# A change to a kernel

A Trainium2 kernel in raw Bass. Each change is traced through the code before it is run; then its result is given, and at the end why.

## The inputs

The reference program's inputs, by name, type and shape:

~~~text
x: float32 [625, 256]
src: int32 [20625]
dst: int32 [20625]
edge_weight: float32 [20625]
L0_gnn_W1: float32 [256, 256]
L0_gnn_b1: float32 [256]
L0_gnn_g1: float32 [256]
L0_gnn_be1: float32 [256]
L0_gnn_W2: float32 [256, 256]
L0_gnn_b2: float32 [256]
L0_gnn_g2: float32 [256]
L0_gnn_be2: float32 [256]
L0_gnn_eps: float32 [1]
L0_mix_Wqkv: float32 [768, 256]
L0_mix_bqkv: float32 [768]
L0_mix_Wproj: float32 [256, 256]
L0_mix_bproj: float32 [256]
L0_mix_temperature: float32 [1, 8, 1, 1]
L0_ffn_gate_w: float32 [256, 8]
L0_ffn_gate_b: float32 [8]
L0_ffn_W1: float32 [8, 256, 512]
L0_ffn_b1: float32 [8, 512]
L0_ffn_W2: float32 [8, 512, 256]
L0_ffn_b2: float32 [8, 256]
~~~

## The kernel

This version passes the check below. Parts that the changes do not touch are left out, as marked.

~~~python
from contextlib import ExitStack
import concourse.bass as bass
from concourse import mybir
F32 = mybir.dt.float32
BF16 = mybir.dt.bfloat16
F16 = mybir.dt.float16
I32 = mybir.dt.int32
ALU = mybir.AluOpType
ACT = mybir.ActivationFunctionType
AX = mybir.AxisListType
RMAX = bass.bass_isa.ReduceOp.max
N = 625
H, D = 8, 32
D1 = D + 1
VP = 3 * D1
C = 256
NT, R = 5, 125
KC = C // 128
HALF = 313
NP = 2 * HALF
PW = 628
E = 20625
NX, HID = 8, 512
MC = HID // 128
XTILES = (2 * N - NX) // 128 + NX
XTILES_MIN = -(-2 * N // 128)
EXPERT = KC * HID + MC * C
LN_EPS = 1e-5
FAR = 3e38
GROUP = 7
GROUPS = 3
TILES_REG = GROUP * GROUPS
REGIONS = H
TILES = TILES_REG * REGIONS
REAL_TILES = -(-E // 128)
STEP = 81
WIN = 18
BEFORE = 6
KEYS = WIN * NT
TILE_OFF = [(j * 128 * N) // E for j in range(TILES_REG)]
REG_NODES = TILE_OFF[-1] + WIN
REG_COLS = REG_NODES * NT
AW = STEP * (REGIONS - 1) + REG_NODES
COL = {n: i for i, n in enumerate(["gb1", "gb1_", "gg1", "gg1_", "gbe1", "gbe1_",
                                   "gb2", "gb2_", "gg2", "gg2_", "gbe2", "gbe2_"])}
COL_FB1 = 12
COLS = COL_FB1 + NX * MC
ROW_BQKV, ROW_BPROJ, ROW_GB, ROW_TEMP, ROW_EPS = 0, 768, 1024, 1032, 1040
ROWS = 1041
CST_ID, CST_IOTA, CST_KEY = 0, 128, 256
CST_RANK = CST_KEY + TILES
CST_DST = CST_RANK + NX
CST_TRI = CST_DST + N
CST_THR = CST_TRI + 128
CST_LT = CST_THR + NT
CST_G = CST_LT + NX * NX
CST_ROW = CST_G + XTILES
CST_EMPTY = CST_ROW + 2 * NT
CSTS = CST_EMPTY + XTILES
SCALE2 = float(D) ** 0.5
SCALE = float(D) ** 0.25
SHIFT = SCALE2
REST = 2.0 * (float(D) - 0.5 * SCALE2 * SCALE2)
def graph_layer(nc, x, esrc, edst, ew, cst, cols, rows, wqkvT, wprojT, gw1, gw2, gatew, fw1, fw2, fb2, out):
    with ExitStack() as ctx:
        def sb(name, shape, dt=F32):
            return ctx.enter_context(nc.sbuf_tensor(name, shape, dt))
        def sem(name):
            return ctx.enter_context(nc.semaphore(name))
        ps = ctx.enter_context(nc.psum_tensor("ps", [128, 8, 512], F32))
        ps16 = ps[:, :, :].bitcast(F16)
        TS = R + 1
# ... lines 73 to 75 left out
        rows_sb = sb("rows_sb", [128, ROWS])
        src_i = sb("src_i", [128, TILES], I32)
        dst_i = sb("dst_i", [128, TILES], I32)
        w_sb = sb("w_sb", [128, TILES])
        wqkv_sb = sb("wqkv_sb", [128, KC, 3 * C])
        wproj_sb = sb("wproj_sb", [128, KC, C])
# ... lines 82 to 86 left out
        W_WORK = 2 * EXPERT
        W_OH = W_WORK + 2 * NT * PW
# ... lines 89 to 100 left out
        zeros = sb("zeros", [128, 512], BF16)
        srcf = sb("srcf", [128, TILES])
        dstf = sb("dstf", [128, TILES])
        chunk = sb("chunk", [128, TILES])
        srow = sb("srow", [128, TILES])
        key = sb("key", [128, TILES])
        out_lo = sb("out_lo", [128, TILES])
        out_win = sb("out_win", [128, TILES])
        w_out = sb("w_out", [128, TILES])
        any_p = sb("any_p", [128, 1])
        any_all = sb("any_all", [128, 1])
# ... lines 112 to 117 left out
        A = A_space[0:R, 0:NT * AW].rearrange("p (c n) -> p c n", c=NT)
        full_dst = oh_key[:, 0:1].rearrange("p g q k -> p (g q k)")
        full_src = sb("full_src", [128, R])
        in_chunk = sb("in_chunk", [128, TILES])
        qk = sb("qk", [R, NT, 2 * C])
        v1 = sb("v1", [R, NT, H, D1])
# ... lines 124 to 137 left out
        P = work[0:R, :].bitcast(F16).rearrange("p (s k j n) -> p s k j n", s=2, k=NT, j=2)
# ... lines 139 to 174 left out
        before = sb("before", [R, NX, NX])
# ... lines 176 to 226 left out
        region_ps, region_added = sem("region_ps"), sem("region_added")
        full_ready, full_used, full_ps, full_added = (sem(n) for n in ("full_ready", "full_used", "full_ps", "full_added"))
        adj_zeroed, adj_ready, chunk_set = sem("adj_zeroed"), sem("adj_ready"), sem("chunk_set")
        scores_ready, squares_ready, parts_ready, pv_done, rest_added, head_step, y_ready, yT_ps, yT_ready = (
# ... lines 231 to 246 left out
        x2n_rows = nc.dram_tensor("x2n_rows", (N, C), F32, kind="Internal").ap()
        y_pairs = nc.dram_tensor("y_pairs", (2 * N + XTILES * 128, C), F32, kind="Internal").ap()
        MIX = (2, 3, 6, 7, 4)
        BIAS = ((4, 0), (4, C), (6, 0), (6, C), (7, 0))
        block = ctx.enter_context(nc.Block())
        @block.sync
        def _(sp):
            for t in range(NT):
                sp.dma_start(x_sb[:, t, :], x[t * R:(t + 1) * R, :]).then_inc(x_in[t], 16)
                if t == 1:
                    sp.dma_start(cst_sb[:, 0:CST_KEY], cst[:, 0:CST_KEY]).then_inc(ident_in, 16)
            sp.dma_start(wqkv_sb[:, :, :], wqkvT.rearrange("(k p) n -> p k n", p=128)).then_inc(wqkv_in, 16)
            sp.dma_start(rows_sb[:, :], rows.partition_broadcast(128)).then_inc(rows_in, 16)
            sp.dma_start(src_i[:, :], esrc[:, :]).then_inc(edges_in, 16)
            sp.dma_start(dst_i[:, :], edst[:, :]).then_inc(edges_in, 16)
            sp.dma_start(w_sb[:, :], ew[:, :]).then_inc(edges_in, 16)
            sp.dma_start(cst_sb[:, CST_KEY:CSTS], cst[:, CST_KEY:CSTS]).then_inc(cst_in, 16)
            sp.dma_start(cols_sb[:, :], cols[:, :]).then_inc(cols_in, 16)
            for dst, src in ((wproj_sb, wprojT), (gw1_sb, gw1), (gw2_sb, gw2), (gatew_sb, gatew)):
                sp.dma_start(dst[:, :, :], src.rearrange("(k p) n -> p k n", p=128)).then_inc(wsmall_in, 16)
            sp.dma_start(fb2_sb[:, :], fb2[:, :]).then_inc(wsmall_in, 16)
            def expert(e):
                sp.dma_start(arena[:, e * EXPERT:e * EXPERT + KC * HID].rearrange("p (k n) -> p k n", k=KC),
                             fw1[e].rearrange("(k p) n -> p k n", p=128)).then_inc(fw_in, 16)
                sp.dma_start(arena[:, e * EXPERT + KC * HID:(e + 1) * EXPERT].rearrange("p (k n) -> p k n", k=MC),
                             fw2[e].rearrange("(k p) n -> p k n", p=128)).then_inc(fw_in, 16)
# ... lines 273 to 297 left out
        def _(pool):
# ... lines 299 to 302 left out
            def then(ins):
                steps[0] += 1
                ins.then_inc(pool_step, 1)
                pool.wait_ge(pool_step, steps[0])
# ... lines 307 to 315 left out
            def rows_out(i, s):
                pool.wait_ge(head_step, i * 6 + (3 * s + 3))
                vr = vrest[:, bass.ds(i * (2 * D1) + s * D1, D)]
                nc.gpsimd.tensor_tensor(ysum[:, s, :, 0:D], ysum[:, s, :, 0:D],
                                        vr.unsqueeze(1).to_broadcast([R, NT, D]), ALU.add).then_inc(rest_added, 1)
                pool.wait_ge(rest_added, i * 2 + (s + 1))
                nc.gpsimd.tensor_tensor(y[:, :, bass.ds(i * (2 * D) + s * D, D)], ysum[:, s, :, 0:D],
                                        rden[:, s, :].unsqueeze(2).to_broadcast([R, NT, D]), ALU.mult).then_inc(y_ready, 1)
            def weigh_regions(i, rows):
                for n in range(2 * GROUPS):
                    g = n % GROUPS
                    pool.wait_ge(key_ready, i * (2 * GROUPS) + (n + 1))
                    pool.wait_ge(group_free, i * (2 * GROUPS) + (n + 1))
                    wt = w_sb[:, bass.ds(i * (2 * TILES_REG) + n * GROUP, GROUP)]
                    nc.gpsimd.tensor_tensor(oh_dst[:, g], oh_key[:, g], wt.unsqueeze(2).to_broadcast([128, GROUP, KEYS]),
                                            ALU.mult).then_inc(dst_ready, 1)
                    if g == 0 and rows is not None:
                        rows_out(rows, n // GROUPS)
# ... lines 334 to 348 left out
            def scatter(g):
                pool.wait_ge(y_copied, g + 2)
                nc.gpsimd.indirect_dma_start(
                    out=y_pairs[:, :], out_offset=bass.IndirectOffsetOnAxis(ap=dest_i[:, g:g + 1], axis=0),
                    in_=y_all[:, g * C:(g + 1) * C], in_offset=None).then_inc(y_scattered, 16)
            for g in range(XTILES):
                if g < XTILES_MIN:
                    scatter(g)
                else:
                    with pool.If(n_tiles > g):
                        scatter(g)
        t_lines = t_line[:, :, :].rearrange("p h j -> p (h j)")
        @block.scalar
        def _(act):
            def row_std(layer, t):
                act.wait_ge(ln_var, layer * NT + t + 1)
                nc.scalar.activation(std[0:R, t:t + 1], mv[0:R, t, 1:2], ACT.Sqrt, bias=eps_c[0:R, :]).then_inc(ln_std, 1)
# ... lines 366 to 407 left out
            def y_out():
                for t in range(NT):
                    act.wait_ge(yT_ps, t + 1)
                    nc.scalar.copy(yT[:, :, t * R:(t + 1) * R],
                                   ps[:, 2 + t % 2, 0:KC * R].rearrange("p (m r) -> p m r", m=KC)).then_inc(yT_ready, 1)
            def linear_out(layer):
                for a in range(2):
                    for m in range(KC):
                        act.wait_ge(lin_ps, (layer * 2 + a) * KC + m + 1)
                        if layer == 1 and a == 0 and m == 0:
                            act.wait_ge(bn_ready, 2)
                        b = cols_sb[:, (COL["gb1"] if layer == 0 else COL["gb2"]) + m:][:, 0:1]
                        nc.scalar.activation(hT[:, m, a * HALF:(a + 1) * HALF], ps[:, 4 * m + a, 0:HALF],
                                             ACT.Identity, bias=b).then_inc(lin_ready, 1)
            def bn_std(layer):
                act.wait_ge(bvar_ready, layer + 1)
                nc.scalar.activation(bstd[:, :], bmv[:, :, 1], ACT.Sqrt, bias=eps_c[:, :]).then_inc(bstd_ready, 1)
# ... lines 425 to 445 left out
            def gelu(g):
                e = act.value_load(meta_i[0:1, bass.ds(g, 1)], min_val=0, max_val=NX - 1)
                nc.scalar.activation(warm[:, 0:1], eps_c[:, :], ACT.Gelu).then_inc(warmed, 1)
                act.wait_ge(warmed, g + 1)
                act.wait_ge(h_turned, g + 1)
                for m in range(MC):
                    b = cols_sb[:, bass.ds(e * MC + (COL_FB1 + m), 1)]
                    nc.scalar.activation(hT_t[:, m, :], ps[:, 1, m * 128:(m + 1) * 128], ACT.Gelu,
                                         bias=b).then_inc(gelu_ready, 1)
# ... lines 455 to 458 left out
        def _(dve):
            steps = [0]
            def then(ins):
                steps[0] += 1
                ins.then_inc(dve_step, 1)
                dve.wait_ge(dve_step, steps[0])
            def mark(ins):
                steps[0] += 1
                ins.then_inc(dve_step, 1)
                return steps[0]
            def seen(step):
                dve.wait_ge(dve_step, step)
# ... lines 471 to 510 left out
            nc.vector.scalar_tensor_tensor(srow[:, :], chunk[:, :], -float(R), srcf[:, :], ALU.mult, ALU.add)
            then(nc.vector.scalar_tensor_tensor(key[:, :], dstf[:, :], float(NT), cst_sb[:, CST_KEY:CST_KEY + TILES],
                                                ALU.mult, ALU.add))
            then(nc.vector.tensor_tensor(key[:, :], key[:, :], chunk[:, :], ALU.add))
# ... lines 515 to 518 left out
            def group_tiles(i, s, g):
                return bass.ds(i * (2 * TILES_REG) + (s * GROUPS + g) * GROUP, GROUP)
            def key_rows(i, s, g):
                dve.wait_ge(group_free, i * (2 * GROUPS) + (s * GROUPS + g + 1))
                nc.vector.tensor_tensor(oh_key[:, g], iota[:, 0:KEYS].unsqueeze(1).to_broadcast([128, GROUP, KEYS]),
                                        key[:, group_tiles(i, s, g)].unsqueeze(2).to_broadcast([128, GROUP, KEYS]),
                                        ALU.is_equal).then_inc(key_ready, 1)
            def src_rows(i, s, g):
                nc.vector.tensor_tensor(oh_src[:, g], iota[:, 0:R].unsqueeze(1).to_broadcast([128, GROUP, R]),
                                        srow[:, group_tiles(i, s, g)].unsqueeze(2).to_broadcast([128, GROUP, R]),
                                        ALU.is_equal).then_inc(src_ready, 1)
            def one_hots_ahead():
                for g in range(GROUPS):
                    key_rows(0, 0, g)
                    src_rows(0, 0, g)
# ... lines 534 to 583 left out
            def add_region(i, r):
                dve.wait_ge(region_ps, i * 2 + (r + 1))
                dve.wait_ge(region_added, i * 2 + (r + 2))
                span = A[:, :, bass.ds(i * (2 * STEP) + r * STEP, REG_NODES)]
                nc.vector.tensor_tensor(span, span, ps[0:R, r, 0:REG_COLS].rearrange("p (d c) -> p c d", c=NT),
                                        ALU.add).then_inc(region_added, 1)
            def rows_sum(i, s):
                dve.wait_ge(pv_done, i * 2 + (s + 3))
                dve.wait_ge(y_ready, i * 2 + (s + 1))
                nc.vector.tensor_reduce(ysum[:, s], ps[0:R, 6 + s, 0:NT * VP].rearrange("p (t d j) -> p t d j", t=NT, j=3),
                                        AX.X, ALU.add).then_inc(head_step, 1)
            def rows_weight(i, s):
                dve.wait_ge(head_step, i * 6 + (3 * s + 1))
                nc.vector.tensor_tensor(rden[:, s, :], ysum[:, s, :, D],
                                        vrest[:, bass.ds(i * (2 * D1) + (s * D1 + D), 1)].to_broadcast([R, NT]),
                                        ALU.add).then_inc(head_step, 1)
            def rows_inverse(i, s):
                dve.wait_ge(head_step, i * 6 + (3 * s + 2))
                nc.vector.reciprocal(rden[:, s, :], rden[:, s, :]).then_inc(head_step, 1)
            def low(i, s, kt):
                u = s * NT + kt
                dve.wait_ge(squares_ready, i * (2 * NT) + (u + 1))
                nc.vector.tensor_tensor(P[:, s, kt, 1, 0:NP].rearrange("p (a n) -> p a n", a=2),
                                        ps[0:R, 2 + 2 * (u % 2):4 + 2 * (u % 2), 0:HALF],
                                        P[:, s, kt, 0, 0:NP].rearrange("p (a n) -> p a n", a=2),
                                        ALU.subtract).then_inc(parts_ready, 1)
            def head(prev, this, following):
                def at(where, step, *args):
                    if where is not None:
                        step(*where, *args)
# ... lines 614 to 638 left out
            with dve.If(anyf > 0):
                dve.sem_inc(full_used, 1)
                for c in range(NT):
# ... lines 642 to 645 left out
                    dve.wait_ge(chunk_set, 2 * c + 2)
                    with dve.Fori(0, TILES) as t:
                        dve.wait_ge(full_used, t + (c * TILES + 1))
                        nc.vector.tensor_scalar(full_dst[:, 0:N], cst_sb[:, CST_DST:CST_DST + N],
                                                dstf[:, bass.ds(t, 1)], None, ALU.is_equal)
# ... lines 651 to 654 left out
                    for a, n0, n1 in ((0, 0, HALF), (1, HALF, N)):
                        nc.vector.tensor_tensor(A[:, c, BEFORE + n0:BEFORE + n1], A[:, c, BEFORE + n0:BEFORE + n1],
                                                ps[0:R, a, 0:n1 - n0], ALU.add).then_inc(full_added, 1)
            dve.sem_inc(adj_ready, 1)
            low(last, 1, 4)
            def aggregate():
                for a in range(2):
                    for m in range(KC):
                        dve.wait_ge(agg_ps, a * KC + m + 1)
                        nc.vector.scalar_tensor_tensor(gT[:, m, a * HALF:(a + 1) * HALF],
                                                       xnT[:, m, a * HALF:(a + 1) * HALF], eps1[:, :],
                                                       ps[:, 4 * m + a, 0:HALF], ALU.mult, ALU.add).then_inc(agg_ready, 1)
# ... lines 667 to 694 left out
            def add_branches(t):
                dve.wait_ge(mix_ps, t + 1)
                nc.vector.tensor_tensor(acc[:, t, :], acc[:, t, :], ps[0:R, MIX[t], 0:C],
                                        ALU.add).then_inc(mix_added, 1)
            row_norm(acc, x2n, x2n_ready, 1, add_branches, lambda t: dve.wait_ge(mix_added, t + 1))
            def per_row(op_out, a, b, op):
                return nc.vector.tensor_tensor(op_out, a, b[:, :].unsqueeze(2).to_broadcast([R, NT, NX]), op)
# ... lines 702 to 731 left out
            def per_choice(dst, of_te):
                return nc.vector.tensor_tensor(dst[:, :, :, :].rearrange("p j t e -> p j (t e)"), tops_jt,
                                               of_te.unsqueeze(1).to_broadcast([R, 2, NT * NX]), ALU.mult)
# ... lines 735 to 759 left out
            places = mark(nc.vector.tensor_scalar(place_i[:, :], rank_i[:, :], 127, None, ALU.bitwise_and))
            seen(step)
            step = mark(nc.vector.tensor_tensor(base_of[:, :, :], tops_rows,
                                                base_e[:, :].unsqueeze(1).to_broadcast([R, 2 * NT, NX]), ALU.mult))
            seen(places)
            nc.vector.tensor_tensor(oh_place[:, :, :], iota[0:R, :].unsqueeze(1).to_broadcast([R, 2 * NT, 128]),
                                    place_i[:, :].unsqueeze(2).to_broadcast([R, 2 * NT, 128]), ALU.is_equal)
            seen(step)
            then(nc.vector.tensor_reduce(base_f[:, :], base_of[:, :, :], AX.X, ALU.add))
            then(nc.vector.tensor_tensor(tile_f[:, :], tile_i[:, :], base_f[:, :], ALU.add))
            then(nc.vector.tensor_tensor(oh_tile[:, :, :],
                                         iota[0:R, 0:XTILES].unsqueeze(1).to_broadcast([R, 2 * NT, XTILES]),
                                         tile_f[:, :].unsqueeze(2).to_broadcast([R, 2 * NT, XTILES]), ALU.is_equal))
            nc.vector.tensor_tensor(row_tile[:, :, :], oh_tile[:, :, :],
                                    cst_sb[0:R, CST_ROW:CST_ROW + 2 * NT].unsqueeze(2).to_broadcast([R, 2 * NT, XTILES]),
                                    ALU.mult).then_inc(place_ready, 1)
            then(nc.vector.tensor_tensor(end_e[:, :], base_e[:, :], tiles_e[:, :], ALU.add))
            then(nc.vector.tensor_tensor(past[:, :, :],
                                         cst_sb[0:R, CST_G:CST_G + XTILES].unsqueeze(2).to_broadcast([R, XTILES, NX]),
                                         end_e[:, :].unsqueeze(1).to_broadcast([R, XTILES, NX]), ALU.is_ge))
            nc.vector.tensor_reduce(meta[:, 0:XTILES], past[:, :, :], AX.X, ALU.add)
            then(nc.vector.tensor_copy(meta[:, XTILES:XTILES + 1], end_e[:, NX - 1:NX]))
            nc.vector.tensor_copy(meta_i[:, :], meta[:, :]).then_inc(meta_ready, 1)
            dve.wait_ge(slots_ps, 1)
            then(nc.vector.tensor_scalar(token_2[:, :], ps[:, 0, 0:XTILES], -1.0, 0.0, ALU.add, ALU.max))
            nc.vector.tensor_scalar(token_i[:, :], token_2[:, :], 1, None, ALU.logical_shift_right).then_inc(tokens_ready, 1)
            then(nc.vector.scalar_tensor_tensor(empty[:, :], ps[:, 0, 0:XTILES], 0.0,
                                                cst_sb[:, CST_EMPTY:CST_EMPTY + XTILES], ALU.is_equal, ALU.mult))
            nc.vector.scalar_tensor_tensor(dest_i[:, :], ps[:, 0, 0:XTILES], -1.0, empty[:, :],
                                           ALU.add, ALU.add).then_inc(dest_ready, 1)
            dve.wait_ge(meta_ready, 1)
            n_tiles = dve.value_load(meta_i[0:1, XTILES:XTILES + 1], min_val=XTILES_MIN, max_val=XTILES)
            def copy_xT(g):
                dve.wait_ge(x_turned, g + 2)
                nc.vector.tensor_copy(xT_t[:, :, :],
                                      ps[:, 2, 0:KC * 128].rearrange("p (m r) -> p m r", m=KC)).then_inc(xT_copied, 1)
            def copy_up(g):
                dve.wait_ge(up_ps, g + 1)
                nc.vector.tensor_copy(h_rows[:, :], ps[:, 0, 0:HID]).then_inc(up_copied, 1)
            def copy_y(g):
                dve.wait_ge(down_ps, g + 1)
                nc.vector.tensor_copy(y_all[:, bass.ds(g * C, C)], ps[:, 3, 0:C]).then_inc(y_copied, 1)
            def copy_x(g):
                dve.wait_ge(tiles_here, g + 1)
                dve.wait_ge(x_turned, g + 1)
                nc.vector.tensor_copy(x_rows[:, :], x_all[:, bass.ds(g * C, C)]).then_inc(x_copied, 1)
            copy_x(0)
            copy_xT(0)
            copy_x(1)
            dve.wait_ge(bias_ps, NT)
            for t in range(NT):
                nc.vector.tensor_tensor(acc[:, t, :], acc[:, t, :], ps[0:R, BIAS[t][0], BIAS[t][1]:BIAS[t][1] + C],
                                        ALU.add).then_inc(bias_added, 1)
            copy_up(0)
            copy_xT(1)
            copy_x(2)
            with dve.Fori(0, n_tiles - 1) as g:
                copy_up(g + 1)
                copy_xT(g + 2)
                copy_x(g + 3)
                copy_y(g)
            copy_y(n_tiles - 1)
            for t in range(NT):
                dve.wait_ge(pair_in[t], 16)
                if t == 0:
                    dve.wait_ge(bias_added, NT)
                then(nc.vector.scalar_tensor_tensor(acc[:, t, :], got[:, t, 0, :], wtop[:, 0, t:t + 1], acc[:, t, :],
                                                    ALU.mult, ALU.add))
                nc.vector.scalar_tensor_tensor(acc[:, t, :], got[:, t, 1, :], wtop[:, 1, t:t + 1], acc[:, t, :],
                                               ALU.mult, ALU.add).then_inc(tile_added, 1)
        @block.tensor
        def _(pe):
            pe.sem_inc(group_free, GROUPS)
            pe.sem_inc(region_added, 2)
            pe.sem_inc(parts_ready, 2)
            pe.sem_inc(pv_done, 2)
            pe.sem_inc(y_ready, 2)
            pe.sem_inc(x_turned, 1)
            pe.sem_inc(y_copied, 1)
            pe.wait_ge(ident_in, 16)
            pe.wait_ge(consts_set, 7)
            for t in range(NT):
                pe.wait_ge(xn_ready, t + 1)
                if t >= 2:
                    pe.wait_ge(xT_ready, t - 1)
                for m in range(KC):
                    last = nc.tensor.transpose(ps[:, 2 + t % 2, m * R:(m + 1) * R],
                                               xn[:, t, m * 128:(m + 1) * 128], ident[0:R, 0:R])
                last.then_inc(xT_ps, 1)
            pe.wait_ge(wqkv_in, 16)
            def project(t):
                pe.wait_ge(xT_ready, t + 1)
                if t >= 2:
                    pe.wait_ge(qkv_ready, t - 1)
                for a, n0, n1 in ((0, 0, 512), (1, 512, 768)):
                    for k in range(KC):
                        last = nc.tensor.matmul(ps[0:R, 4 + 2 * (t % 2) + a, 0:n1 - n0],
                                                xnT[:, k, t * R:(t + 1) * R], wqkv_sb[:, k, n0:n1],
                                                start=(k == 0), stop=(k == KC - 1))
                last.then_inc(qkv_ps, 1)
            for t in range(NT):
                project(t)
            for t in range(NT):
                if t == NT - 1:
                    pe.wait_ge(qkv_ready, NT)
                    for c in range(NT):
                        last = nc.tensor.matmul(ps[0:R, 4, 0:H * D1], ones_r[0:R, :],
                                                v1[:, c].rearrange("p h d -> p (h d)"), start=(c == 0), stop=(c == NT - 1))
                    last.then_inc(vsum_ps, 1)
                pe.wait_ge(split_ready, t + 1)
                if t >= 2:
                    pe.wait_ge(qkT_ready, 2 * (t - 1))
                for a in range(2):
                    for h in range(H):
                        last = nc.tensor.transpose(ps16[:, 2 * (t % 2) + a, h * TS:h * TS + R],
                                                   split[:, t, a, h].rearrange("p s d -> p (s d)"), ident16[0:R, 0:R])
                last.then_inc(qkT_ps, 1)
            pe.wait_ge(vrest_ready, 1)
            pe.wait_ge(qkT_ready, 2 * NT)
            def scores(i, s, kt):
                u = s * NT + kt
                pe.wait_ge(parts_ready, i * (2 * NT) + (u + 1))
                head = i * 2 + s
                for a in range(2):
                    last = nc.tensor.matmul(ps[0:R, 2 + 2 * (u % 2) + a, 0:HALF],
                                            kT_flat[:, bass.ds(head * NP + kt * R, R)],
                                            qT_flat[:, bass.ds(head * NP + a * HALF, HALF)], start=True, stop=True)
                last.then_inc(scores_ready, 1)
            def edge_group(i, r, g):
                n = r * GROUPS + g
                pe.wait_ge(src_ready, i * (2 * GROUPS) + (n + 1))
                pe.wait_ge(dst_ready, i * (2 * GROUPS) + (n + 1))
                for q in range(GROUP):
                    at = TILE_OFF[g * GROUP + q] * NT
                    last = nc.tensor.matmul(ps[0:R, r, at:at + KEYS], oh_src[:, g, q, :], oh_dst[:, g, q, :],
                                            start=False, stop=False, skip_group_check=True)
                last.then_inc(group_free, 1)
            def weigh(i, s):
                pe.wait_ge(parts_ready, i * (2 * NT) + ((s + 1) * NT + 2))
                for qt in range(NT):
                    for kt in range(NT):
                        for j in range(2):
                            last = nc.tensor.matmul(ps[:, 6 + s, qt * VP:(qt + 1) * VP],
                                                    P[:, s, kt, j, qt * R:qt * R + 128],
                                                    v3_flat[:, bass.ds(kt * (H * VP) + (i * 2 + s) * VP, VP)],
                                                    start=(kt == 0 and j == 0), stop=(kt == NT - 1 and j == 1))
                last.then_inc(pv_done, 1)
            kT_flat = kT[:, :, :].rearrange("p h n -> p (h n)")
            qT_flat = qT[:, :, :].rearrange("p h n -> p (h n)")
            v3_flat = v3[:, :, :, :].rearrange("p t c j -> p (t c j)")
            def open_region(i, s):
                pe.wait_ge(region_added, i * 2 + (s + 1))
                nc.tensor.matmul(ps[0:R, s, 0:REG_COLS], zeros[:, 0:R], zeros[:, 0:REG_COLS],
                                 start=True, stop=False, skip_group_check=True)
                edge_group(i, s, 0)
            def head(this, following):
                i, s = this
                scores(i, s, 2)
                scores(i, s, 3)
                edge_group(i, s, 1)
                scores(i, s, 4)
                edge_group(i, s, 2)
                nc.tensor.matmul(ps[0:R, s, 0:REG_COLS], zeros[:, 0:R], zeros[:, 0:REG_COLS],
                                 start=False, stop=True, skip_group_check=True).then_inc(region_ps, 1)
                if following:
                    scores(*following, 0)
                    open_region(*following)
                    scores(*following, 1)
                    weigh(i, s)
            pe.wait_ge(v3_ready, NT)
            pe.wait_ge(pads_zeroed, 1)
            pe.wait_ge(flag_ready, 1)
            anyf = pe.value_load(flag[0:1, 0:1], min_val=0, max_val=1)
            scores(0, 0, 0)
            scores(0, 0, 1)
            open_region(0, 0)
            with pe.Fori(0, H // 2 - 1) as i:
                head((i, 0), (i, 1))
                head((i, 1), (i + 1, 0))
            last_pair = H // 2 - 1
            head((last_pair, 0), (last_pair, 1))
            head((last_pair, 1), None)
            pe.wait_ge(region_added, REGIONS + 2)
            with pe.If(anyf > 0):
                for c in range(NT):
                    if c:
                        pe.wait_ge(full_added, 2 * c)
                    for a in range(2):
                        nc.tensor.matmul(ps[0:R, a, 0:HALF], zeros[:, 0:R], zeros[:, 0:HALF],
                                         start=True, stop=False, skip_group_check=True)
                    with pe.Fori(0, TILES) as t:
                        pe.wait_ge(full_ready, t + (c * TILES + 1))
                        for a, n0, n1 in ((0, 0, HALF), (1, HALF, N)):
                            last = nc.tensor.matmul(ps[0:R, a, 0:n1 - n0], full_src[:, :], full_dst[:, n0:n1],
                                                    start=False, stop=False, skip_group_check=True)
                        last.then_inc(full_used, 1)
                    for a in range(2):
                        last = nc.tensor.matmul(ps[0:R, a, 0:HALF], zeros[:, 0:R], zeros[:, 0:HALF],
                                                start=False, stop=True, skip_group_check=True)
                    last.then_inc(full_ps, 1)
            def aggregate(a, m):
                if a == 0 and m == 0:
                    pe.wait_ge(adj_ready, 1)
                for c in range(NT):
                    last = nc.tensor.matmul(ps[:, 4 * m + a, 0:HALF], xn[:, c, m * 128:(m + 1) * 128],
                                            A[:, c, BEFORE + a * HALF:BEFORE + (a + 1) * HALF],
                                            start=(c == 0), stop=(c == NT - 1))
                last.then_inc(agg_ps, 1)
            def linear(layer, w, src):
                for a in range(2):
                    pe.wait_ge(agg_ready, (a + 1) * KC)
                    if layer:
                        pe.wait_ge(bn_ready, a + 1)
                        pe.wait_ge(lin_ready, (a + 1) * KC)
                    for m in range(KC):
                        for k in range(KC):
                            last = nc.tensor.matmul(ps[:, 4 * m + a, 0:HALF], w[:, k, m * 128:(m + 1) * 128],
                                                    src[:, k, a * HALF:(a + 1) * HALF], start=(k == 0), stop=(k == KC - 1))
                        last.then_inc(lin_ps, 1)
            def mix_attention(t):
                for k in range(KC):
                    nc.tensor.matmul(ps[0:R, MIX[t], 0:C], yT[:, k, t * R:(t + 1) * R], wproj_sb[:, k, :],
                                     start=(k == 0), stop=False, skip_group_check=True)
            def mix_gin(t):
                for m in range(KC):
                    last = nc.tensor.matmul(ps[0:R, MIX[t], m * 128:(m + 1) * 128], gT[:, m, t * R:(t + 1) * R], ident,
                                            start=False, stop=(m == KC - 1), skip_group_check=True)
                last.then_inc(mix_ps, 1)
            aggregate(0, 0)
            weigh(H // 2 - 1, 1)
            for a, m in ((0, 1), (1, 0), (1, 1)):
                aggregate(a, m)
            pe.wait_ge(wsmall_in, 80)
            linear(0, gw1_sb, gT)
            pe.wait_ge(y_ready, H + 2)
            for t in range(NT):
                if t >= 2:
                    pe.wait_ge(yT_ready, t - 1)
                for m in range(KC):
                    last = nc.tensor.transpose(ps[:, 2 + t % 2, m * R:(m + 1) * R],
                                               y[:, t, m * 128:(m + 1) * 128], ident[0:R, 0:R])
                last.then_inc(yT_ps, 1)
            pe.wait_ge(yT_ready, NT)
            mix_attention(0)
            linear(1, gw2_sb, uT)
            for t in range(1, 4):
                mix_attention(t)
            pe.wait_ge(lin_ready, 4 * KC)
            mix_attention(4)
            pe.wait_ge(bn_ready, 4)
            for t in range(NT):
                mix_gin(t)
            for u in range(NT + 1):
                if u < NT:
                    pe.wait_ge(x2n_ready, u + 1)
                    for m in range(KC):
                        last = nc.tensor.transpose(ps[:, u % 2, m * R:(m + 1) * R],
                                                   x2n[:, u, m * 128:(m + 1) * 128], ident[0:R, 0:R])
                    last.then_inc(x2T_ps, 1)
                if u >= 1:
                    t = u - 1
                    pe.wait_ge(x2T_ready, t + 1)
                    for k in range(KC):
                        last = nc.tensor.matmul(ps[0:R, 7, t * NX:(t + 1) * NX], x2T[:, k, t * R:(t + 1) * R],
                                                gatew_sb[:, k, :], start=(k == 0), stop=(k == KC - 1))
            last.then_inc(gate_ps, 1)
            pe.wait_ge(sel_ready, 1)
            nc.tensor.matmul(ps[0:R, 5, 0:NT * NX], tri[0:R, 0:R], sel[:, :, :].rearrange("p t e -> p (t e)"),
                             start=True, stop=False, skip_group_check=True)
            for t in range(NT):
                last = nc.tensor.matmul(ps[0:R, 5, (t + 1) * NX:(NT + 1) * NX].rearrange("p (t e) -> p t e", e=NX),
                                        ones16[0:R, 0:R], sel[:, t:t + 1, :].to_broadcast([R, NT - t, NX]),
                                        start=False, stop=(t == NT - 1), skip_group_check=True)
            last.then_inc(rank_ps, 1)
            pe.wait_ge(cw_ready, 1)
            for t in range(NT):
                o = ps[0:NX, 7, t * R:(t + 1) * R] if t < 4 else ps[0:NX, 6, 0:R]
                last = nc.tensor.transpose(o, cw[:, t, :], ident[0:R, 0:R])
            last.then_inc(cwT_ps, 1)
            def expert_biases(t):
                bank, at = BIAS[t]
                nc.tensor.matmul(ps[0:R, bank, at:at + C], cwT[:, t * R:(t + 1) * R],
                                 fb2_sb[:, :], start=True, stop=True).then_inc(bias_ps, 1)
            pe.wait_ge(cwT_ready, 2)
            for t in range(3):
                expert_biases(t)
            pe.wait_ge(place_ready, 1)
            for r in range(2 * NT):
                last = nc.tensor.matmul(ps[:, 0, 0:XTILES], oh_place[:, r, :], row_tile[:, r, :],
                                        start=(r == 0), stop=(r == 2 * NT - 1))
            last.then_inc(slots_ps, 1)
            for t in range(3, NT):
                expert_biases(t)
            pe.wait_ge(dest_ready, 1)
            n_tiles = pe.value_load(meta_i[0:1, XTILES:XTILES + 1], min_val=XTILES_MIN, max_val=XTILES)
            pe.wait_ge(fw_in, 32 * NX)
            def expert_of(g):
                return pe.value_load(meta_i[0:1, bass.ds(g, 1)], min_val=0, max_val=NX - 1)
            def turn_x(g):
                pe.wait_ge(x_copied, g + 1)
                for k in range(KC):
                    last = nc.tensor.transpose(ps[:, 2, k * 128:(k + 1) * 128], x_rows[:, k * 128:(k + 1) * 128], ident)
                last.then_inc(x_turned, 1)
            def up(g, e):
                pe.wait_ge(xT_copied, g + 1)
                for k in range(KC):
                    last = nc.tensor.matmul(ps[:, 0, 0:HID], xT_t[:, k, :],
                                            arena[:, bass.ds(e * EXPERT + k * HID, HID)],
                                            start=(k == 0), stop=(k == KC - 1))
                last.then_inc(up_ps, 1)
            def turn_h(g):
                pe.wait_ge(up_copied, g + 1)
                for m in range(MC):
                    last = nc.tensor.transpose(ps[:, 1, m * 128:(m + 1) * 128], h_rows[:, m * 128:(m + 1) * 128], ident)
                last.then_inc(h_turned, 1)
            def down(g, e):
                pe.wait_ge(y_copied, g + 1)
                pe.wait_ge(gelu_ready, (g + 1) * MC)
                for m in range(MC):
                    last = nc.tensor.matmul(ps[:, 3, 0:C], hT_t[:, m, :],
                                            arena[:, bass.ds(e * EXPERT + (KC * HID + m * C), C)],
                                            start=(m == 0), stop=(m == MC - 1))
                last.then_inc(down_ps, 1)
            turn_x(0)
            up(0, expert_of(0))
            turn_x(1)
            with pe.Fori(0, n_tiles - 1) as g:
                turn_h(g)
                up(g + 1, expert_of(g + 1))
                turn_x(g + 2)
                down(g, expert_of(g))
            turn_h(n_tiles - 1)
            down(n_tiles - 1, expert_of(n_tiles - 1))
def kernel(**inputs):
    import numpy as np
    import concourse.bacc as bacc
    from concourse.bass_utils import run_bass_kernel_spmd
    a = {k: np.asarray(v) for k, v in inputs.items()}
    f32 = np.float32
    def edge_tiles(v, fill):
        pad = np.full(TILES * 128, fill, v.dtype)
        pad[:E] = v
        return np.ascontiguousarray(pad.reshape(TILES, 128).T)
    cst = np.zeros((128, CSTS), f32)
    cst[:, CST_ID:CST_ID + 128] = np.eye(128, dtype=f32)
    cst[:, CST_IOTA:CST_IOTA + 128] = np.arange(128, dtype=f32)
    first = [STEP * (t // TILES_REG) + TILE_OFF[t % TILES_REG] for t in range(TILES)]
    cst[:, CST_KEY:CST_KEY + TILES] = np.array([NT * (BEFORE - f) for f in first], f32)
    cst[:, CST_RANK:CST_RANK + NX] = np.arange(NX, 0, -1, dtype=f32)
    cst[:, CST_DST:CST_DST + N] = np.arange(N, dtype=f32)
    cst[:, CST_TRI:CST_TRI + 128] = np.triu(np.ones((128, 128), f32), 1)
    cst[:, CST_THR:CST_THR + NT] = 128 * np.arange(NT, dtype=f32)
    cst[:, CST_LT:CST_LT + NX * NX] = np.tril(np.ones((NX, NX), f32), -1).reshape(-1)
    cst[:, CST_G:CST_G + XTILES] = np.arange(XTILES, dtype=f32)
    p = np.arange(128, dtype=f32)[:, None]
    cst[:, CST_ROW:CST_ROW + 2 * NT] = 1 + 2 * (p + R * np.arange(2 * NT)[None] % (R * NT)) + np.arange(2 * NT)[None] // NT
    cst[:, CST_EMPTY:CST_EMPTY + XTILES] = 2 * N + 1 + p + 128 * np.arange(XTILES)[None]
    def by_partition(v):
        return v.reshape(-1, 128).T
    cols = np.concatenate([by_partition(a["L0_gnn_" + k]) for k in ("b1", "g1", "be1", "b2", "g2", "be2")]
                          + [by_partition(a["L0_ffn_b1"].reshape(-1))], axis=1)
    rows = np.concatenate([a["L0_mix_bqkv"], a["L0_mix_bproj"], a["L0_ffn_gate_b"],
                           a["L0_mix_temperature"].reshape(-1), a["L0_gnn_eps"]])
    arrays = {
        "x": a["x"], "esrc": edge_tiles(a["src"], 0), "edst": edge_tiles(a["dst"], N - 1),
        "ew": edge_tiles(a["edge_weight"], 0), "cst": cst, "cols": cols, "rows": rows,
        "wqkvT": a["L0_mix_Wqkv"].T, "wprojT": a["L0_mix_Wproj"].T, "gw1": a["L0_gnn_W1"], "gw2": a["L0_gnn_W2"],
        "gatew": a["L0_ffn_gate_w"], "fw1": a["L0_ffn_W1"], "fw2": a["L0_ffn_W2"], "fb2": a["L0_ffn_b2"],
    }
    arrays = {k + "_dram": np.ascontiguousarray(v) for k, v in arrays.items()}
    nc = bacc.Bacc("TRN2", target_bir_lowering=False, num_devices=1)
    args = [nc.dram_tensor(k, v.shape, mybir.dt.from_np(v.dtype), kind="ExternalInput").ap() for k, v in arrays.items()]
    out = nc.dram_tensor("out_dram", (N, C), F32, kind="ExternalOutput").ap()
    graph_layer(nc, *args, out)
    r = run_bass_kernel_spmd(nc, [arrays], core_ids=[0])
    return r.results[0]["out_dram"]
~~~

## The check

Each version is built for the chip and then run in the instruction-level simulator with its race detector on. The run must end, and the outputs must be finite and agree with the reference within bounds. A version can fail by a data race, a semaphore race, a deadlock, NaN or inf, wrong values, a read of memory that it has not written, or a refusal by the build. The simulator fills memory that was never written with NaN and refuses most reads of bytes that still belong to an earlier tile.

## Change 1, to the kernel above

~~~diff
--- before.py
+++ after.py
@@ -1104,7 +1104,7 @@
     cst[:, CST_ID:CST_ID + 128] = np.eye(128, dtype=f32)
     cst[:, CST_IOTA:CST_IOTA + 128] = np.arange(128, dtype=f32)
     first = [STEP * (t // TILES_REG) + TILE_OFF[t % TILES_REG] for t in range(TILES)]
-    cst[:, CST_KEY:CST_KEY + TILES] = np.array([NT * (BEFORE - f) for f in first], f32)
+    cst[:, CST_KEY:CST_KEY + TILES] = np.array([NT * (BEFORE - f + (900 if f % 3 == 0 else 0)) for f in first], f32)
     cst[:, CST_RANK:CST_RANK + NX] = np.arange(NX, 0, -1, dtype=f32)
     cst[:, CST_DST:CST_DST + N] = np.arange(N, dtype=f32)
     cst[:, CST_TRI:CST_TRI + 128] = np.triu(np.ones((128, 128), f32), 1)
~~~

### Trace

1. The diff has one hunk, on the host side: `cst[:, CST_KEY:CST_KEY + TILES]` gains `NT * 900` = 4500 for each tile whose window start `f` is a multiple of 3. No shape, instruction, bank or semaphore count changes. The altered values reach `cst_sb[:, CST_KEY:...]`, then `key`, then the window one-hots, the out-of-window weights and `anyf`.

2. Which tiles move? `TILE_OFF[j] = j*128*625//20625` gives 0, 3, 7, 11, 15, ..., 77, and `STEP` = 81 is itself a multiple of 3. So residues repeat in all eight regions; tiles j=0 (f=0) and j=1 (f=3) are moved, j=2 (f=7) is not. Real edges with nonzero weight are certainly among the moved tiles, tile 0 first.

3. What does the key become? `key = NT*dst + cst + chunk`. For tile 0 with dst=0, chunk=2 it was 30+2 = 32; it becomes 4532. `key_rows` compares with `iota[:, 0:KEYS]`, KEYS = 18*5 = 90, so every moved edge gets an all-zero row. The largest key, below 5*(625+906) = 7655, is exact in fp32. Nothing is indexed by key, so no access goes out of bounds; the region matmuls simply add zero for these edges.

4. Are those edges lost? The kernel has `out_lo`, `out_win`, `w_out`, `any_p`, `any_all` and `flag`, with `dve.If(anyf > 0)` and `pe.If(anyf > 0)`. The lines that form `w_out` are left out; their names and the printed branch fit a weight kept for edges outside the window. The branch compares `CST_DST` with `dstf`, neither touched by the diff, so it does not depend on the shifted key to place an edge. Moved edges would enter A there and unmoved ones through the regions, each once.

5. Do the branch semaphores balance? TILES = 168. DVE gives `full_used` 1, and waits `t + (c*168 + 1)`: at c=0,t=0 it needs 1 and has it. PE waits `full_ready` at the same count, then increments `full_used` to 2, which admits t=1. At c=2,t=0 DVE needs 337 = 1+336, met after two chunks. At c=4,t=167 it needs 840 = 1+839. PE's `full_added` waits are 2, 4, 6, 8, two increments per chunk. The counts close, subject to left-out lines for `full_ready` and `full_ps`.

6. Could the branches wait on each other through attention work? PE enters after `region_added` reaches 10, that is 2 plus eight `add_region` calls by DVE. `low(last, 1, 4)` follows DVE's branch, and only `weigh(H // 2 - 1, 1)`, after PE's branch, needs its `parts_ready`. No cycle shows.

7. Storage: `full_dst` aliases `oh_key[:, 0:1]`, 7*90 = 630 elements, and 625 are used. Its old readers are Pool's multiplies; those feed `dst_ready`, PE's matmuls, `region_ps`, then `add_region` on DVE, closing that reuse. Banks 0 and 1 were last read by `add_region`; `pe.wait_ge(region_added, REGIONS + 2)` precedes the zero matmuls, whose `start=True` over 313 columns opens both banks. A is addressed at 6..630 of AW = 81*7+95 = 662 columns.

8. The newly taken exit: are the last adds into A (c=4) finished before `aggregate(0, 0)` writes bank 0 and later reads A? PE waits only `adj_ready`, raised by `dve.sem_inc(adj_ready, 1)` directly after the adds; nothing printed waits for `full_added` 10. The Trainium skill, on PSUM, warns that an increment on a trailing sequencer nop does not signal completion, while an increment on a drain does. What `sem_inc` emits is not printed. If it follows completion of earlier DVE work, the exit is ordered; if not, a race on bank 0 and A appears. This remains the one open risk.

9. Values: a moved edge contributes its weight once, by a one-hot product with fp32 accumulation in PSUM, as in the regions. Only the summation order changes, so agreement with the reference is expected.

10. Weighed: the shift empties some windows but should drive those edges into the exact fallback, whose counts, banks and aliases hold. The riskiest new access is aggregate's read of A and write of bank 0 after the last fallback adds; the line that must close it is `dve.sem_inc(adj_ready, 1)`, placed after them in DVE order. The forecast is a pass, with a data race there as the main alternative.

Verdict before the run: it passes the check (chance of passing: 62 in 100).

### Result

The version failed with a data race.

~~~text
PsumBankConflict: PSUM bank conflict (core 0): PE WRITE(ps) and the earlier DVE READ(ps) both use PSUM bank 0, partitions 0-31, and nothing orders them: the earlier instruction is DVE instruction #1916 and engine PE is only synchronized with DVE instructions through #1915.
Prior Instruction I-1428 : DVE TensorTensor wait:S[full_ps]>=5 out=[dt.float32@A_space_set+2654:[[4352, 125], [1, 313]]] in=[dt.float32@A_space_set+2654:[[4352, 125], [1, 313]], dt.float32@ps_set:[[4096, 125], [1, 313]]] op=AluOpType.add  update:S[full_added]++1
Current Instruction I-2542 :  PE Matmult wait:S[adj_ready]>=1 out=[dt.float32@ps_set:[[4096, 128], [1, 313]]] in=[dt.float32@A_space_set+6:[[4352, 125], [1, 313]], dt.float32@xn_set:[[1280, 125], [1, 128]]] start_tensor_calc=True stop_tensor_calc=False tile_size=(128, 128) tile_position=(0, 0) 
~~~

## Trying a fix

Step 8 found it. DVE #1916 is the c=4, a=0 add (A offset 2654 = 4*662+6, bank 0); PE's `aggregate(0, 0)` matmul waits only `adj_ready`, covering DVE through #1915. `adj_ready` must follow `full_added` 10, which also covers the a=1 add.

~~~diff
--- before.py
+++ after.py
@@ -656,4 +656,5 @@
                         nc.vector.tensor_tensor(A[:, c, BEFORE + n0:BEFORE + n1], A[:, c, BEFORE + n0:BEFORE + n1],
                                                 ps[0:R, a, 0:n1 - n0], ALU.add).then_inc(full_added, 1)
+                dve.wait_ge(full_added, 2 * NT)
             dve.sem_inc(adj_ready, 1)
             low(last, 1, 4)
~~~

Inside the branch DVE now waits until both adds of all five chunks have completed, so `adj_ready` carries them to PE, for banks 0 and 1 and for A. The count is exactly 10, and each add depends only on `full_ps`, which PE raises before it waits for `adj_ready`, so no cycle arises. The remaining risk is in the left-out fallback lines: a later race over reused storage, or wrong values that this first fault hid. Chance of passing: 85 in 100.

The patched version passed the check.

The run bears out the cause: with completion of all ten adds put before `adj_ready`, the check passes; the patched version was not run on a chip. The patch cures the fault, and it also makes DVE wait for the adds before `low(last, 1, 4)`. That `adj_ready` "must follow" `full_added` 10 is too strict: `pe.wait_ge(full_added, 2 * NT)` at the end of PE's branch would order the same accesses. "each add depends only on `full_ps`" is false: DVE also waits `chunk_set` and `full_used` before it. The left-out waits stay unchecked.

## Why change 1 failed

The deciding rule is the Trainium skill's, on PSUM: semaphore ops are sequencer instructions, so an increment from one can fire once earlier work is dispatched, not complete. The add that the message names exists only in the branch, so the branch ran here. The original kernel has the same branch lines and passed, which points to a branch not taken; there `pe.wait_ge(region_added, REGIONS + 2)` ordered the regions' adds.

On a chip, the skill says, a TensorE write against a VectorE read in one bank and quadrant at the same time raises `PSUM_COLLISION` (not run).

The trace in hindsight. Step 8 reached the right place, then stopped at "What `sem_inc` emits is not printed". The page it cites lists semaphore ops as executed on the sequencer, so a standalone `dve.sem_inc` cannot stand for completion of the adds; the question was answerable. Step 10 then took that line as the one that "must close" the access and forecast a pass.

Step 5 listed the `full_added` waits as 2, 4, 6, 8 and said "The counts close". That holds for the printed waits being met, but it does not order the exit: ten increments are made, and nothing printed waits for the last two, as step 8 noticed.

Steps 3 and 4 were right that the edges are rerouted rather than lost, and the patched version's pass agrees.

To carry over. When a change makes a rarely taken branch run, check its exit: find what makes the next user of its memory wait for the completion of its last engine instructions. A standalone `sem_inc` after them orders only their dispatch, unless a wait for their completion or an explicit drain stands before it.
